# A change to a kernel

A Trainium2 kernel in Tile for eight cores. Each change is traced through the code before it is run; then its result is given, and at the end why.

## The inputs

From the reference program:

~~~python
kernel_name = 'mk_adaln_d1_jaxref_r8_b23a58'
~~~

The reference program's inputs, by name, type and shape, before any split over the cores:

~~~text
L0_attn_x: bfloat16 [2, 2048, 128]
L0_attn_Wi: bfloat16 [384, 128]
L0_attn_conv_w: bfloat16 [192, 1, 4]
L0_attn_conv_b: bfloat16 [192]
L0_attn_Wg: bfloat16 [384, 192]
L0_attn_bg: bfloat16 [384]
L0_attn_forget_base: bfloat16 [192]
L0_attn_Wo: bfloat16 [128, 192]
L0_ffn_centroids: bfloat16 [8, 128]
L0_ffn_ln_g: bfloat16 [8, 128]
L0_ffn_ln_b: bfloat16 [8, 128]
L0_ffn_w1: bfloat16 [8, 128, 512]
L0_ffn_b1: bfloat16 [8, 512]
L0_ffn_w2: bfloat16 [8, 512, 128]
L0_ffn_b2: bfloat16 [8, 128]
L0_c: bfloat16 [2, 128]
L0_wmod: bfloat16 [128, 768]
~~~

## The kernel

This version passes the check below.

~~~python
import math
import ml_dtypes
import numpy as np
import concourse.bass as bass
import concourse.tile as tile
from concourse import mybir
from concourse.libnrt import ArmIdentity
from concourse.kernels.custom_comms.operand import get_peer_info
F32 = mybir.dt.float32
F16 = mybir.dt.float16
I32 = mybir.dt.int32
BF = mybir.dt.bfloat16
AF = mybir.ActivationFunctionType
OP = mybir.AluOpType
ENG = mybir.EngineType
GROUPS = [list(range(8))]
D = 128
HID = 192
NT = 4
E = 8
FF = 512
EPS = 1e-5
WARM0 = 8
WARM1 = 0
WARM2 = 6
def input_shard_spec():
    return {
        "L0_attn_x": ("core_a", ("core_b", "hbm"), None),
        "L0_c": ("core_a", None),
    }
def _core_table():
    t = np.zeros((8, 128, 20), np.float32)
    for r in range(8):
        t[r, :, 0] = 0.0 if r % 4 == 0 else 1.0
        t[r, :, 1] = 0.0 if r % 4 == 3 else 1.0
        if r > 0:
            t[r, :, 2 + r - 1] = 1.0
            for j in range(3):
                t[r, 3 * (r - 1) + j, 16 + j] = 1.0
    return t.reshape(1024, 20)
def _consts_b():
    t = np.zeros((128, 288), np.float32)
    t[:, 0:128] = np.eye(128)
    t[:, 128:256] = np.triu(np.ones((128, 128)), 1)
    t[:, 256:288] = np.tile(np.arange(8) - 16, 4)[None, :]
    return t.astype(ml_dtypes.bfloat16)
def _consts_16():
    return np.eye(128, dtype=np.float16)
def _consts_f():
    t = np.zeros((128, 298), np.float32)
    t[:, 296] = np.arange(128) * 128 - 2048
    t[:, 297] = t[:, 296] + 127
    t[:, 0:8] = np.arange(8)[None, :] * 128 + np.arange(128)[:, None] - 2048
    t[:, 8:40] = np.tile(np.arange(8, 0, -1), 4)[None, :]
    t[:, 40:168] = np.eye(128)
    t[:, 168:296] = np.eye(128) - 1.0 / 128
    return t
def kernel(tc, ins, outs):
    nc = tc.nc
    x_in = ins["L0_attn_x"]
    Wi, conv_w, conv_b = ins["L0_attn_Wi"], ins["L0_attn_conv_w"], ins["L0_attn_conv_b"]
    Wg, bg, fb, Wo = ins["L0_attn_Wg"], ins["L0_attn_bg"], ins["L0_attn_forget_base"], ins["L0_attn_Wo"]
    cent, ln_g, ln_b = ins["L0_ffn_centroids"], ins["L0_ffn_ln_g"], ins["L0_ffn_ln_b"]
    w1, b1, w2, b2 = ins["L0_ffn_w1"], ins["L0_ffn_b1"], ins["L0_ffn_w2"], ins["L0_ffn_b2"]
    c_in, wmod_in = ins["L0_c"], ins["L0_wmod"]
    out = outs[0]
    core_d = nc.inline_tensor(_core_table(), name="core_c")
    cb_d = nc.inline_tensor(_consts_b(), name="consts_b")
    c16_d = nc.inline_tensor(_consts_16(), name="consts_16")
    iota_d = nc.inline_tensor((np.arange(1024) - 2048).astype(np.float16).reshape(1, 1024), name="iota_c")
    cf_d = nc.inline_tensor(_consts_f(), name="consts_f")
    sb_cm = tc.sbuf_pool(name="sb", bufs=1)
    ps_cm = tc.psum_pool(name="ps", bufs=1)
    with sb_cm as sb, ps_cm as ps, tc.manual_schedule(engines={ENG.PE, ENG.DVE, ENG.Activation, ENG.Pool}):
        V, A, T, G = nc.vector, nc.scalar, nc.tensor, nc.gpsimd
        def S(shape, dt, name):
            return sb.tile(shape, dt, name=name)
        def P(shape, dt, name, tag, bufs):
            return ps.tile(shape, dt, name=name, tag=tag, bufs=bufs)
        xf = x_in[:, :, :].flatten_outer_dims()
        DV = (0, 1, 3, 5, 7)
        x_sb = S([128, NT, D], BF, "x_sb")
        xhs = S([3, D], BF, "xhs")
        xh = S([24, D], BF, "xh")
        core = S([128, 20], F32, "core")
        c_col = S([128, 1], BF, "c_col")
        rf = S([3, 64], BF, "rf")
        rb = S([9, 128], BF, "rb")
        wi = S([128, 4, D], BF, "wi")
        cwb = S([128, HID, 4], BF, "cwb")
        wmod = S([128, 6 * D], BF, "wmod")
        wg = S([128, 3, HID], BF, "wg")
        wo = S([128, HID], BF, "wo")
        cstb = S([128, 288], BF, "cstb")
        id16 = S([128, 128], F16, "id16")
        iota = S([128, 1024], F16, "iota")
        cstf = S([128, 298], F32, "cstf")
        cg = S([24, D], BF, "cg")
        b1r = S([8, FF], BF, "b1r")
        b2r = S([8, D], BF, "b2r")
        w1_sb = S([128, E, FF], BF, "w1_sb")
        w2_sb = S([128, E, 4, D], BF, "w2_sb")
        epsc = S([128, 1], F32, "epsc")
        pre0 = S([128, 1], F32, "pre0")
        V.memset(epsc[:], EPS)
        ecol = S([128, 1], F32, "ecol")
        V.memset(ecol[:], math.e)
        zb = S([128, 512], BF, "zb")
        V.memset(zb[:], 0.0)
        one6 = S([128, 1], F32, "one6")
        V.memset(one6[:], 1.0 + 1e-6)
        st = S([128, NT + 1, 6], F32, "st")
        mv = S([128, NT + 1, 2], F32, "mv")
        pay = S([128, 4], F32, "pay")
        V.memset(pay[:], 0.0)
        onesb = S([128, 128], BF, "onesb")
        V.memset(onesb[:], 1.0)
        wgT_t = S([128, 384], F16, "wgT_t")
        V.memset(wgT_t[:], 0.0)
        z16 = S([128, 128], F16, "z16")
        V.memset(z16[:], 0.0)
        b2g = S([128, D], BF, "b2g")
        b2x = S([8, D], BF, "b2x")
        bz = S([128, 5, 4, 8], BF, "bz")
        allo = [S([128, 7, 2 * D], BF, "allo%d" % i) for i in range(2)]
        V.memset(allo[0][:], 0.0)
        dmy = P([128, 512], F32, "dmy", "y", 1)
        with nc.allow_non_contiguous_dma(reason="small parameter columns"):
            wiv = Wi[:, :].rearrange("(g r) d -> r g d", r=HID)
            wgv = Wg[:, :].rearrange("(g r) d -> r g d", r=HID)
            A.activation(pre0[:], epsc[:], AF.Sqrt)
            nc.sync.dma_start(out=x_sb[:], in_=xf[:, :].rearrange("(p i) d -> p i d", i=NT))
            nc.sync.dma_start(out=xhs[:], in_=xf[509:512, :])
            A.dma_start(out=c_col[:], in_=c_in[0, :].unsqueeze(1))
            A.dma_start(out=wi[:, 0:4:2, :], in_=wiv[0:128])
            A.dma_start(out=wi[0:64, 1:4:2, :], in_=wiv[128:192])
            pid_s = nc.sync.partition_id()
            nc.sync.dma_start(out=core[:], in_=core_d[bass.ds(pid_s * 128, 128), :])
            nc.sync.dma_start(out=wg[:, 0:2, :], in_=wgv[0:128])
            nc.sync.dma_start(out=wg[0:64, 2, :], in_=wgv[128:192, 0])
            nc.sync.dma_start(out=wg[64:128, 2, :], in_=wgv[128:192, 1])
            G.dma_start(out=cstb[:], in_=cb_d[:, :])
            G.dma_start(out=wmod[:, 0:384], in_=wmod_in[:, 0:384])
            G.dma_start(out=cwb[:].rearrange("p h k -> p (h k)"), in_=conv_w[:, :, :].rearrange("h o k -> o (h k)").broadcast_to((128, HID * 4)))
            with tc.collective(replica_groups=GROUPS, shared_outs=[xh[:]], sems=1, stream="halo") as cc:
                (recv,) = cc.sems
                inc = cc.remote_dma_broadcast_einops(xh[:], xhs[:], remote_sem=recv, repeat="R p f -> S (R p) f")
                cc.wait_inc(recv, inc, acquire=[xh[:]])
            nsc = S([128, 1], F32, "nsc")
            ex = S([128, 1], F32, "ex")
            V.bn_stats(out=st[:, 0, :], in_=x_sb[:, 0, :])
            V.bn_stats(out=st[:, 1, :], in_=x_sb[:, 1, :])
            V.tensor_scalar(nsc[:], c_col[:], -1.0, 80.0, op0=OP.mult, op1=OP.min)
            V.bn_stats(out=st[:, 2, :], in_=x_sb[:, 2, :])
            V.bn_stats(out=st[:, 3, :], in_=x_sb[:, 3, :])
            for i in range(NT):
                V.bn_aggr(out=mv[:, i, :], in_=st[:, i, :])
            G.tensor_tensor(ex[:], ecol[:], nsc[:], OP.pow)
            A.copy(allo[1][:], zb[:, 0:256].unsqueeze(1).broadcast_to((128, 7, 256)))
            nc.sync.dma_start(out=rb[0:3].rearrange("a (r b) -> a r b", r=2), in_=conv_b[:].rearrange("(a b) -> a b", b=64).unsqueeze(1).broadcast_to((3, 2, 64)))
            nc.sync.dma_start(out=rb[3:9].rearrange("a (r b) -> a r b", r=2), in_=bg[:].rearrange("(a b) -> a b", b=64).unsqueeze(1).broadcast_to((6, 2, 64)))
            nc.sync.dma_start(out=rf[:], in_=fb[:].rearrange("(a b) -> a b", b=64))
            nc.sync.dma_start(out=cstf[:], in_=cf_d[:, :])
            nc.sync.dma_start(out=wmod[:, 384:768], in_=wmod_in[:, 384:768])
            nc.sync.dma_start(out=wo[:], in_=Wo[:, :])
            nc.sync.dma_start(out=cg[0:8], in_=cent[:, :])
            nc.sync.dma_start(out=cg[8:16], in_=ln_g[:, :])
            nc.sync.dma_start(out=cg[16:24], in_=ln_b[:, :])
            w1v = w1[:, :, :].rearrange("e d f -> d e f")
            nc.sync.dma_start(out=w1_sb[:, 0:4, :], in_=w1v[:, 0:4, :])
            nc.sync.dma_start(out=w1_sb[:, 4:8, :], in_=w1v[:, 4:8, :])
            nc.sync.dma_start(out=id16[:], in_=c16_d[:, :])
            nc.sync.dma_start(out=b1r[:], in_=b1[:, :])
            nc.sync.dma_start(out=b2r[:], in_=b2[:, :])
            nc.sync.dma_start(out=w2_sb[:], in_=w2[:, :, :].rearrange("e (f c) d -> f e c d", c=4))
            nc.sync.dma_start(out=iota[:], in_=iota_d[:, :].broadcast_to((128, 1024)))
        identb = cstb[:, 0:128]
        utri = cstb[:, 128:256]
        ebase = cstb[:, 256:288]
        ident = cstf[:, 40:168]
        cmat = cstf[:, 168:296]
        def warm(n, src=None):
            for _ in range(n):
                if src is None:
                    T.matmul(dmy[:], zb[:, 0:128], zb[:], start=True, stop=True)
                else:
                    T.matmul(dmy[:], z16[:], src, start=True, stop=True)
        def tr(dst, src, k):
            T.transpose(dst, src, identb[0:k, 0:k])
        warm(WARM0)
        sg = S([128, 1], F32, "sg")
        shl = S([128, 2], BF, "shl")
        wiP = P([128, 4, 128], BF, "wiP", "t", 2)
        for a in (2, 0):
            tr(wiP[:, a, :], wi[:, a, :], 128)
        for a in (3, 1):
            for q in range(2):
                tr(wiP[:, a, q * 64:q * 64 + 64], wi[0:64, a, :], 64)
        sd1 = S([128, NT + 1], F32, "sd1")
        A.activation(sd1[:, 0:NT], mv[:, 0:NT, 1], AF.Sqrt, bias=epsc[:])
        wiT = S([128, 4 * 128], F16, "wiT")
        A.copy(wiT[:], wiP[:].rearrange("p a b -> p (a b)"))
        modp = P([128, 6, 2], F32, "modp", "t", 2)
        uTm = S([128, 4, 128], F16, "uTm")
        uTt = S([128, 4, 128], F16, "uTt")
        def tap_m(eng, k):
            eng.tensor_tensor(uTm[:, k, :], wiT[:, 256:384], cwb[:, 0:128, k], OP.mult)
        tap_m(G, 0)
        for k in (3, 2, 1, 0):
            G.tensor_tensor(uTt[:, k, :].rearrange("p (a b) -> p a b", a=2), wiT[:, 384:512].rearrange("p (a b) -> p a b", a=2),
                            cwb[:, 128:192, k].unsqueeze(1).broadcast_to((128, 2, 64)), OP.mult)
        G.memset(b2g[:], 0.0)
        G.memset(bz[:], 0.0)
        modc = S([128, 6], F32, "modc")
        r1 = S([128, NT + 1], F32, "r1")
        V.reciprocal(r1[:, 0:NT], sd1[:, 0:NT])
        ca1 = S([128, 1], F32, "ca1")
        xn = S([128, NT, D], BF, "xn")
        xnh = S([24, D], F32, "xnh")
        hT = S([128, 3 + 512], F16, "hT")
        xq = [P([128, 256], BF, "xp%d" % j, "m", 4) for j in range(2)]
        xp = [q[:].rearrange("p (a b) -> p a b", b=128) for q in xq]
        colp = P([128, 24], F32, "colp", "z", 1)
        xph = colp[:, 12:15]
        gp = P([128, 384], BF, "gp", "m", 4)
        gp2 = P([64, 384], BF, "gp2", "m", 4)
        small = [lambda: V.reciprocal(sg[:], sg[:]),
                 lambda: V.tensor_tensor(shl[:, 0:1], sg[:], c_col[:], OP.mult),
                 lambda: V.scalar_tensor_tensor(shl[:, 1:2], c_col[:], sg[:], shl[:, 0:1], op0=OP.mult, op1=OP.subtract),
                 lambda: V.bn_stats(out=st[0:24, NT, :], in_=xh[:])]
        V.tensor_scalar(sg[:], ex[:], 1.0, None, op0=OP.add)
        for i in range(NT):
            V.tensor_scalar(xn[:, i, :], x_sb[:, i, :], mv[:, i, 0:1], r1[:, i:i + 1], op0=OP.subtract, op1=OP.mult)
            tr(xq[i // 2][:, (i % 2) * 128:(i % 2) * 128 + 128], xn[:, i, :], 128)
            small[i]()
            if i == 2:
                for j in range(3):
                    T.matmul(modp[:, j, :], wmod[:, j * D:(j + 1) * D], shl[:], start=True, stop=True)
        V.tensor_reduce(out=modc[:, 0:3], in_=modp[:, 0:3], axis=mybir.AxisListType.X, op=OP.add)
        V.bn_aggr(out=mv[0:24, NT, :], in_=st[0:24, NT, :])
        V.tensor_scalar(ca1[:], modc[:, 1:2], 1.0, None, op0=OP.add)
        for a in range(3):
            tr(gp[:, a * 128:(a + 1) * 128], wg[:, a, 0:128], 128)
            tr(gp2[:, a * 128:(a + 1) * 128], wg[:, a, 128:192], 128)
        warm(WARM1)
        tap_m(V, 3)
        hTv = hT[:, 3:515].rearrange("d (p i) -> d i p", i=NT)
        A.activation(hTv[:, 0:2, :], xp[0], AF.Identity, scale=ca1[:], bias=modc[:, 0:1])
        V.tensor_scalar(hTv[:, 2:4, :], xp[1], ca1[:], modc[:, 0:1], op0=OP.mult, op1=OP.add)
        tap_m(V, 2)
        A.activation(sd1[0:24, NT:NT + 1], mv[0:24, NT, 1:2], AF.Sqrt, bias=epsc[0:24])
        tap_m(V, 1)
        wgT_m = S([128, 384], F16, "wgT_m")
        A.copy(wgT_t[0:64], gp2[:])
        ra = S([3, 2, 64], F32, "ra")
        A.activation(ra[:], rf[:].unsqueeze(1).broadcast_to((3, 2, 64)), AF.Softplus)
        A.activation(pre0[:], epsc[:], AF.Tanh)
        colv = S([128, 8], F32, "colv")
        cp3 = colp[:, 0:12].rearrange("p (a b) -> p a b", b=3)
        cv2 = colv[:].rearrange("p (a b) -> p a b", b=2)
        T.matmul(colp[:, 3:12], rb[:], identb[0:9, 0:9], start=True, stop=True)
        V.reciprocal(r1[0:24, NT:NT + 1], sd1[0:24, NT:NT + 1])
        V.tensor_copy(cv2[0:64, 1:4, :], cp3[0:64, 1:4, 0:3:2])
        V.tensor_copy(cv2[64:128, 1:4, :], cp3[64:128, 1:4, 1:3])
        V.tensor_copy(colv[64:128, 5:6], colp[64:128, 11:12])
        ca0 = S([128, 2], F32, "ca0")
        G.tensor_tensor(ca0[:, 0:1], ca1[:], core[:, 0:1], OP.mult)
        G.tensor_tensor(ca0[:, 1:2], modc[:, 0:1], core[:, 0:1], OP.mult)
        V.tensor_scalar(xnh[:], xh[:], mv[0:24, NT, 0:1], r1[0:24, NT:NT + 1], op0=OP.subtract, op1=OP.mult)
        def clampsign(dst, src, shape, nm):
            p = S(shape, F32, nm + "_p")
            n = S(shape, F32, nm + "_n")
            G.tensor_scalar(p[:], src, 0.25, -0.25, op0=OP.max, op1=OP.add)
            G.tensor_scalar(n[:], src, -0.25, None, op0=OP.min)
            G.tensor_scalar(dst, src, 0.0, 0.5, op0=OP.is_ge, op1=OP.mult)
            G.tensor_tensor(p[:], p[:], n[:], OP.add)
            G.tensor_tensor(dst, dst, p[:], OP.add)
        gah = S([128, 1], F32, "gah")
        clampsign(gah[:], modc[:, 2:3], [128, 1], "ga")
        G.tensor_scalar(gah[:], gah[:], 0.5, None, op0=OP.mult)
        wos16 = S([128, 256], F16, "wos16")
        G.tensor_scalar(wos16[:, 0:HID], wo[:], gah[:], None, op0=OP.mult)
        G.tensor_copy(wos16[:, HID:256], wos16[:, 128:HID])
        uP_m = P([128, 512], F32, "uP_m", "m", 4)
        uP_t = P([128, 512], F32, "uP_t", "m", 4)
        gP_m = P([128, 512], F32, "gP_m", "m", 4)
        gP_t = P([128, 512], F32, "gP_t", "m", 4)
        def conv(up_, w, ks=(3, 2, 1, 0)):
            for k in ks:
                T.matmul(up_[:, 3 - k:512], w[:, k, :], hT[:, 3:3 + 512 - (3 - k)], start=(k == 3), stop=(k == 0))
        def conv_halo(up_, w):
            for k in (0, 1, 2):
                T.matmul(up_[:, 0:3 - k], w[:, k, :], hT[:, k:3], start=(k == 0), stop=(k == 2))
        u_m = S([128, 512], F16, "u_m")
        u_t = S([128, 512], F16, "u_t")
        rows = S([128, 3, D], F32, "rows")
        sb_bc = rows[:, 0, :]
        hb = S([128, 3], F32, "hb")
        V.tensor_copy(wgT_m[:], gp[:])
        conv(uP_m, uTm)
        conv(uP_t, uTt, (3, 2))
        T.matmul(xph, xnh[:], core[0:24, 16:19], start=True, stop=True)
        conv(uP_t, uTt, (1, 0))
        V.tensor_scalar(u_m[:], uP_m[:], colv[:, 2:3], None, op0=OP.add)
        V.tensor_scalar(hT[:, 0:3], xph, ca0[:, 0:1], ca0[:, 1:2], op0=OP.mult, op1=OP.add)
        conv_halo(colp[:, 16:19], uTm)
        conv_halo(colp[:, 20:23], uTt)
        V.tensor_scalar(u_t[:], uP_t[:], colv[:, 3:4], None, op0=OP.add)
        V.tensor_scalar(hb[:], colv[:, 4:7], 0.5, None, op0=OP.mult)
        V.tensor_tensor(u_m[:, 0:3], colp[:, 16:19], u_m[:, 0:3], OP.add)
        V.tensor_tensor(u_t[:, 0:3], colp[:, 20:23], u_t[:, 0:3], OP.add)
        modq = dmy[:, 0:6].rearrange("p (a b) -> p a b", b=2)
        for j in range(3, 6):
            T.matmul(modq[:, j - 3, :], wmod[:, j * D:(j + 1) * D], shl[:], start=True, stop=True)
        rowp = P([128, 3, D], F32, "rowp", "t", 2)
        for k in range(2):
            T.matmul(rowp[:].rearrange("p a d -> p (a d)"), shl[:, k:k + 1].broadcast_to((128, 128)), wmod[:, 3 * D:6 * D],
                     start=(k == 0), stop=(k == 1))
        V.tensor_copy(rows[:], rowp[:])
        V.tensor_reduce(out=modc[:, 3:6], in_=modq, axis=mybir.AxisListType.X, op=OP.add)
        fP = [P([128, 512], F32, "fP0", "m", 4), P([128, 512], F32, "fP1", "m", 4), P([128, 512], F32, "fP2", "z", 1)]
        T.matmul(fP[0][:], wgT_m[:, 0:128], u_m[:], start=True, stop=False)
        T.matmul(fP[0][:], wgT_t[:, 0:128], u_t[:], start=False, stop=True)
        T.transpose(colp[:, 0:3], ra[:].rearrange("a b c -> a (b c)"), ident[0:3, 0:3])
        cgp = P([128, 24], BF, "cgp", "t", 2)
        tr(cgp[:], cg[:], 24)
        V.tensor_copy(cv2[0:64, 0:1, :], cp3[0:64, 0:1, 0:3:2])
        V.tensor_copy(cv2[64:128, 0:1, :], cp3[64:128, 0:1, 1:3])
        m4 = S([128, 2], F32, "m4")
        V.tensor_scalar(m4[:], colv[:, 0:2], -4.0, None, op0=OP.mult)
        cgT = S([128, 24], F32, "cgT")
        V.tensor_copy(cgT[:], cgp[:])
        T.matmul(fP[1][:], wgT_m[:, 256:384], u_m[:], start=True, stop=False)
        T.matmul(fP[1][:], wgT_t[:, 256:384], u_t[:], start=False, stop=True)
        T.matmul(fP[2][:], wgT_m[:, 128:256], u_m[:], start=True, stop=False)
        T.matmul(fP[2][:], wgT_t[:, 128:256], u_t[:], start=False, stop=True)
        T.matmul(gP_m[:], wiT[:, 0:128], hT[:, 3:515], start=True, stop=True)
        T.matmul(gP_t[:], wiT[:, 128:256], hT[:, 3:515], start=True, stop=True)
        T0 = S([128, 512], F32, "T0")
        T1 = S([128, 512], F32, "T1")
        T2 = S([128, 512], F16, "T2")
        al_m = S([128, 512], F32, "al_m")
        al_t = S([64, 512], F32, "al_t")
        sT = S([128, 2], F32, "sT")
        A.activation(T0[:], fP[0][:], AF.Tanh, scale=0.5, bias=hb[:, 0:1], accum_out=sT[:, 0:1])
        A.activation(al_m[:], T0[:], AF.Exp, scale=m4[:, 0:1], bias=m4[:, 0:1])
        A.activation(T1[:], fP[1][:], AF.Tanh, scale=0.5, bias=hb[:, 1:2], accum_out=sT[:, 1:2])
        A.activation(al_t[:], T1[0:64, :], AF.Exp, scale=m4[0:64, 1:2], bias=m4[0:64, 1:2])
        a2_m = S([128, 512], F32, "a2_m")
        a2_t = S([64, 512], F32, "a2_t")
        pl = S([128, 2], F32, "pl")
        aT = S([128, 2], F32, "aT")
        gb_bc = S([128, D], F32, "gb_bc")
        clampsign(gb_bc[:], rows[:, 2, :], [128, D], "gb")
        G.tensor_tensor(a2_m[:], al_m[:], al_m[:], OP.mult)
        G.tensor_tensor(a2_t[:], al_t[:], al_t[:], OP.mult)
        lnbT = S([128, 8], BF, "lnbT")
        V.tensor_copy(lnbT[:], cgT[:, 16:24])
        b1x = dmy[:, 0:32].rearrange("p (c e) -> p c e", e=8)
        for c in range(4):
            T.matmul(b1x[:, c, :], b1r[:, c::4], identb[0:8, 0:8], start=True, stop=False)
            for e in range(E):
                T.matmul(b1x[:, c, e:e + 1], w1_sb[:, e, c::4], lnbT[:, e:e + 1], start=False, stop=(e == E - 1))
        sst = S([128, 6], F32, "sst")
        smv = S([128, 2], F32, "smv")
        V.bn_stats(out=sst[:], in_=sb_bc)
        V.bn_aggr(out=smv[:], in_=sst[:])
        vse = S([128, 1], F32, "vse")
        V.tensor_scalar(vse[:], smv[:, 1:2], EPS, None, op0=OP.add)
        rm = S([128, 138], F32, "rm")
        rw = S([128, 10], F32, "rw")
        wcol = S([128, 1], F32, "wcol")
        G.tensor_scalar(wcol[:], modc[:, 4:5], 1.0, None, op0=OP.add)
        G.tensor_scalar(rw[:, 0:8], cgT[:, 0:8], wcol[:], None, op0=OP.mult)
        G.tensor_scalar(rw[:, 8:9], modc[:, 3:4], smv[:, 0:1], wcol[:], op0=OP.subtract, op1=OP.mult)
        G.tensor_scalar(rw[:, 8:9], rw[:, 8:9], 2.0 / D, None, op0=OP.mult)
        G.tensor_scalar(rw[:, 9:10], wcol[:], 1.0 / D, None, op0=OP.mult)
        xt_t = S([64, 512], F16, "xt_t")
        w1s = S([128, E, FF], BF, "w1s")
        def scale_w1(es):
            for e in es:
                V.tensor_scalar(w1s[:, e, :], w1_sb[:, e, :], cgT[:, 8 + e:9 + e], None, op0=OP.mult)
        scale_w1(range(0, 4))
        Ah_m = S([128, 2, 512], F16, "Ah_m")
        Ac_m, hl_m = Ah_m[:, 0, :], Ah_m[:, 1, :]
        hA_t = S([128, 512], F16, "hA_t")
        iu_m = S([128, 512], F16, "iu_m")
        iu_t = S([64, 512], F16, "iu_t")
        V.scalar_tensor_tensor(pl[:], sT[:], 512.0, m4[:], op0=OP.add, op1=OP.mult)
        A.activation(aT[:], pl[:], AF.Exp)
        A.activation(T2[:], fP[2][:], AF.Tanh, scale=0.5, bias=hb[:, 2:3])
        V.tensor_tensor_scan(Ac_m, al_m[:], zb[:], 1.0, OP.mult, OP.add)
        V.scalar_tensor_tensor(iu_t[:], T1[64:128, :], 1.0, u_t[64:128, :], op0=OP.add, op1=OP.mult)
        V.scalar_tensor_tensor(iu_m[:], T2[:], 1.0, u_m[:], op0=OP.add, op1=OP.mult)
        b1s = S([128, 4, 8], F32, "b1s")
        b1sb = S([128, E, 4], BF, "b1sb")
        nb1 = S([128, E, 4], F32, "nb1")
        V.tensor_copy(b1s[:], b1x)
        V.tensor_copy(b1sb[:].rearrange("p e c -> p c e"), b1s[:])
        V.tensor_scalar(nb1[:], b1sb[:], -1.0, None, op0=OP.mult)
        V.tensor_scalar(pay[:, 0:1], aT[:, 0:1], core[:, 1:2], None, op0=OP.mult)
        V.tensor_scalar(pay[64:128, 2:3], aT[0:64, 1:2], core[64:128, 1:2], None, op0=OP.mult)
        woT = S([128, 256], F16, "woT")
        rmps = S([128, 18], F32, "rmps")
        be_m = S([128, 512], F16, "be_m")
        be_t = S([64, 512], F16, "be_t")
        A.activation(be_m[:], a2_m[:], AF.Sqrt, scale=-1.0, bias=one6[:])
        A.activation(be_t[:], a2_t[:], AF.Sqrt, scale=-1.0, bias=one6[0:64])
        G.tensor_tensor(xt_t[:], iu_t[:], be_t[:], OP.mult)
        xt_m = S([128, 512], F16, "xt_m")
        G.tensor_scalar(rm[:, 0:128], rows[:, 1, :], 1.0, None, op0=OP.add)
        G.tensor_tensor(rm[:, 0:128], rm[:, 0:128], cmat, OP.mult)
        G.tensor_tensor(b2g[0:8], b2r[:], gb_bc[0:8], OP.mult)
        for e in (0, 1, 3, 5, 7, 2, 4, 6):
            G.tensor_tensor(w2_sb[:, e], w2_sb[:, e], gb_bc[:].unsqueeze(1).broadcast_to((128, 4, D)), OP.mult)
        V.tensor_tensor(xt_m[:], iu_m[:], be_m[:], OP.mult)
        V.tensor_tensor_scan(hl_m, al_m[:], xt_m[:], 0.0, OP.mult, OP.add)
        V.tensor_tensor_scan(hA_t[0:64, :], al_t[:], xt_t[:], 0.0, OP.mult, OP.add)
        g_m = S([128, 512], F16, "g_m")
        g_t = S([128, 512], F16, "g_t")
        A.activation(g_m[:], gP_m[:], AF.Gelu)
        A.activation(g_t[:], gP_t[:], AF.Gelu)
        rmp = P([128, 18], F32, "rmp", "t", 2)
        T.matmul(rmp[:, 0:10], cmat, rw[:], start=True, stop=True)
        T.matmul(rmp[:, 10:18], modc[:, 3:4].broadcast_to((128, 128)), cgT[:, 0:8], start=True, stop=True)
        wop = P([128, 256], F16, "wop", "t", 2)
        T.transpose(wop[:, 0:128], wos16[:, 0:128], id16[:])
        T.transpose(wop[:, 128:256], wos16[:, 128:256], id16[:])
        A.copy(woT[:], wop[:])
        A.copy(rmps[:], rmp[:])
        A.copy(rm[:, 128:138], rmps[:, 0:10])
        A.activation(pre0[:], epsc[:], AF.Sqrt)
        warm(4, hl_m)
        V.tensor_scalar(pay[:, 1:2], hl_m[:, 511:512], core[:, 1:2], None, op0=OP.mult)
        V.tensor_scalar(pay[64:128, 3:4], hA_t[0:64, 511:512], core[64:128, 1:2], None, op0=OP.mult)
        rec = S([128, 8, 4], F32, "rec")
        with tc.collective(replica_groups=GROUPS, shared_outs=[rec[:]], sems=1, stream="carry") as cc:
            (recv,) = cc.sems
            inc = cc.remote_dma_broadcast_einops(rec[:], pay[:], remote_sem=recv, repeat="R p f -> S p R f")
            cc.wait_inc(recv, inc, acquire=[rec[:]])
        gh_m = S([128, 512], F16, "gh_m")
        gA_m = S([128, 512], F16, "gA_m")
        ght = S([128, 512], F16, "ght")
        V.tensor_tensor(gh_m[:], g_m[:], hl_m, OP.mult)
        V.tensor_tensor_scan(hA_t[64:128, :], al_t[:], zb[0:64, :], 1.0, OP.mult, OP.add)
        V.tensor_tensor(gA_m[:], g_m[:], Ac_m, OP.mult)
        V.tensor_tensor(ght[:], g_t[:], hA_t[:], OP.mult)
        for e in range(4, 6):
            A.activation(w1s[:, e, :], w1_sb[:, e, :], AF.Copy, scale=cgT[:, 8 + e:9 + e])
        def tk(t, i):
            return t[:].rearrange("c (p i) -> c p i", i=NT)[:, :, i]
        zT = P([128, NT, 128], F32, "zT", "m", 4)
        def perm(t):
            return t[:].rearrange("c (p i) -> c i p", i=NT)
        zP = [P([128, 2, D], F32, "zP0", "z", 1), P([128, 2, D], F32, "zP1", "m", 4)]
        for j in range(2):
            T.matmul(zP[j][:], identb, x_sb[:, 2 * j:2 * j + 2, :], start=True, stop=False)
            for q in range(2):
                T.matmul(zP[j][:, q, :], tk(gh_m, 2 * j + q), woT[:, 0:128], start=False, stop=False)
        T.matmul(zT[:], woT[:, 0:128], perm(gh_m), start=True, stop=False)
        for i in range(NT):
            T.matmul(zT[:, i, :], x_sb[:, i, :], identb, start=False, stop=False)
        pre = S([128, 2, 8], F32, "pre")
        for j in range(2):
            V.tensor_tensor_scan(pre[:, j], rec[:, :, 2 * j], rec[:, :, 2 * j + 1], 0.0, OP.mult, OP.add)
        hin = S([128, 2], F32, "hin")
        hj = S([128, 2, 8], F32, "hj")
        for j in range(2):
            V.scalar_tensor_tensor(hj[:, j], pre[:, j], 1.0, core[:, 2:10], op0=OP.mult, op1=OP.mult, accum_out=hin[:, j:j + 1])
        woh = S([128, D], F16, "woh")
        V.tensor_scalar(woh[:], woT[:, 0:128], hin[:, 0:1], None, op0=OP.mult)
        V.tensor_scalar(woT[64:128, 128:256], woT[64:128, 128:256], hin[64:128, 1:2], None, op0=OP.mult)
        for k, e in enumerate(DV):
            V.tensor_copy(bz[:, k, :, e], b1sb[:, e, :])
        scale_w1(range(6, 8))
        T.matmul(zT[:], woh[:], perm(gA_m), start=False, stop=False)
        T.matmul(zT[:], woT[:, 128:256], perm(ght), start=False, stop=True)
        for j in range(2):
            for q in range(2):
                T.matmul(zP[j][:, q, :], tk(gA_m, 2 * j + q), woh[:], start=False, stop=False)
            for q in range(2):
                T.matmul(zP[j][:, q, :], tk(ght, 2 * j + q), woT[:, 128:256], start=False, stop=(q == 1))
        zTs = S([128, NT, 128], F32, "zTs")
        A.copy(zTs[:, 0:2, :], zT[:, 0:2, :])
        A.copy(zTs[:, 2:4, :], zT[:, 2:4, :])
        def z(i):
            return zP[i // 2][:, i % 2, :]
        x1 = S([128, NT, D], F32, "x1")
        st2 = S([128, NT, 6], F32, "st2")
        mv2 = S([128, NT, 2], F32, "mv2")
        sd2 = S([128, NT], F32, "sd2")
        r2 = S([128, NT], F32, "r2")
        aP = [P([128, 2, 138], F32, "aP%d" % j, "m", 4) for j in range(2)]
        for i in range(NT):
            T.matmul(aP[i // 2][:, i % 2, :], zTs[:, i, :], rm[:], start=True, stop=True)
        bxp = P([8, D], F32, "bxp", "t", 2)
        for k, e in enumerate(DV):
            for c in range(4):
                T.matmul(bxp[:], bz[:, k, c, :], w2_sb[:, e, c, :], start=(k == 0 and c == 0), stop=(k == 4 and c == 3))
        for i in range(NT):
            V.bn_stats(out=st2[:, i, :], in_=z(i))
            if i:
                V.bn_aggr(out=mv2[:, i - 1, :], in_=st2[:, i - 1, :])
        cm = S([128, NT, 10], F32, "cm")
        V.bn_aggr(out=mv2[:, 3, :], in_=st2[:, 3, :])
        V.tensor_copy(cm[:, 0:2, :], aP[0][:, :, 128:138])
        A.activation(sd2[:], mv2[:, :, 1], AF.Sqrt, bias=epsc[:])
        ea2 = S([128, NT], F32, "ea2")
        sqj = S([128, 128], F32, "sqj")
        for i in range(2):
            A.activation(sqj[:], aP[i // 2][:, i % 2, 0:D], AF.Square, scale=float(D) ** -0.5, accum_out=ea2[:, i:i + 1])
        V.reciprocal(r2[:], sd2[:])
        V.tensor_copy(cm[:, 2:4, :], aP[1][:, :, 128:138])
        for i in range(2, 4):
            A.activation(sqj[:], aP[i // 2][:, i % 2, 0:D], AF.Square, scale=float(D) ** -0.5, accum_out=ea2[:, i:i + 1])
        ma2 = S([128, NT], F32, "ma2")
        aff = S([128, NT, E], F32, "aff")
        mu3 = S([128, NT], F32, "mu3")
        mx = S([128, NT], F32, "mx")
        h2 = S([128, NT, D], F32, "h2")
        ohb = S([128, NT, E], BF, "ohb")
        xn3 = S([128, NT, D], BF, "xn3")
        r3 = S([128, NT], F32, "r3")
        t3 = S([128, NT], F32, "t3")
        slm = S([128, NT, E], F32, "slm")
        slot = S([128, NT], F32, "slot")
        sd3 = S([128, NT], F32, "sd3")
        nmr = S([128, NT], F32, "nmr")
        cnts = S([128, E], F32, "cnts")
        slot16 = S([128, NT], F16, "slot16")
        def mod2(i):
            V.scalar_tensor_tensor(h2[:, i, :], aP[i // 2][:, i % 2, 0:D], r2[:, i:i + 1], sb_bc, op0=OP.mult, op1=OP.add)
        V.tensor_tensor(aff[:], cm[:, :, 0:8], r2[:].unsqueeze(2).broadcast_to((128, NT, E)), OP.mult)
        V.tensor_tensor(ma2[:], cm[:, :, 9], cm[:, :, 9], OP.mult)
        V.tensor_tensor(mu3[:], cm[:, :, 9], r2[:], OP.mult)
        V.tensor_tensor(aff[:], aff[:], rmps[:, 10:18].unsqueeze(1).broadcast_to((128, NT, E)), OP.add)
        V.tensor_scalar(mu3[:], mu3[:], smv[:, 0:1], None, op0=OP.add)
        for j in range(2):
            A.copy(x1[:, 2 * j:2 * j + 2, :], zP[j][:])
        V.tensor_reduce(out=mx[:], in_=aff[:], axis=mybir.AxisListType.X, op=OP.max)
        V.tensor_tensor(t3[:], ea2[:], ma2[:], OP.subtract)
        V.tensor_tensor(ohb[:], aff[:], mx[:].unsqueeze(2).broadcast_to((128, NT, E)), OP.is_ge)
        ohf = ohb[:].rearrange("p i e -> p (i e)")
        slp = P([128, 40], F32, "slp", "y", 1)
        T.matmul(slp[:, 0:32], onesb[:], ebase, start=True, stop=False)
        T.matmul(slp[:, 0:32], utri, ohf, start=False, stop=False)
        T.matmul(slp[:, 8:32], onesb[:], ohf[:, 0:24], start=False, stop=False)
        T.matmul(slp[:, 16:32], onesb[:], ohf[:, 0:16], start=False, stop=False)
        T.matmul(slp[:, 24:32], onesb[:], ohf[:, 0:8], start=False, stop=True)
        for i in range(NT):
            T.matmul(slp[:, 32:40], onesb[:], ohb[:, i, :], start=(i == 0), stop=(i == NT - 1))
        dm2 = P([128, 512], F32, "dm2", "t", 2)
        for _ in range(4):
            T.matmul(dm2[:], zb[:, 0:128], zb[:], start=True, stop=True)
        V.tensor_tensor(t3[:], t3[:], r2[:], OP.mult)
        mod2(0)
        V.tensor_tensor(t3[:], t3[:], cm[:, :, 8], OP.add)
        V.tensor_tensor(t3[:], t3[:], r2[:], OP.mult)
        A.activation(sd3[:], t3[:], AF.Sqrt, bias=vse[:])
        mod2(1)
        V.tensor_tensor(slm[:], slp[:, 0:32].rearrange("p (i e) -> p i e", i=NT), ohb[:], OP.mult)
        V.reciprocal(r3[:], sd3[:])
        V.tensor_reduce(out=slot[:], in_=slm[:], axis=mybir.AxisListType.X, op=OP.min)
        V.tensor_copy(cnts[:], slp[:, 32:40])
        V.scalar_tensor_tensor(nmr[:], mu3[:], -1.0, r3[:], op0=OP.mult, op1=OP.mult)
        V.tensor_copy(slot16[:], slot[:])
        gh2 = S([128, NT, D], F32, "gh2")
        res = S([128, NT, D], F32, "res")
        alp = S([128, NT], F32, "alp")
        ea = S([128, NT], F32, "ea")
        cnt = S([128, 1], I32, "cnt")
        xs = S([128, 1024], BF, "xs")
        xsP = [P([128, 512], F32, "xsP", "t", 2) for h in range(2)]
        srP = P([128, 512], F32, "srP", "z", 1)
        for i in range(NT):
            T.matmul(srP[:, i * 128:(i + 1) * 128], slot16[:, i:i + 1].broadcast_to((128, 128)), id16[:],
                     start=True, stop=True)
        for h in range(2):
            for i in range(NT):
                pm = sb.tile([128, 512], BF, name="pm", bufs=8)
                (G if h == 1 and i == NT - 1 else V).tensor_scalar(pm[:], iota[:, h * 512:(h + 1) * 512], slot[:, i:i + 1], None, op0=OP.is_equal)
                if h == 0 and i < 2:
                    mod2(2 + i)
                if h == 0 and i == 3:
                    V.tensor_tensor(b2x[:], bxp[:], b2g[0:8], OP.add)
                if h == 0:
                    A.activation(xn3[:, i, :], h2[:, i, :], AF.Identity, scale=r3[:, i:i + 1], bias=nmr[:, i:i + 1])
                T.matmul(xsP[h][:], xn3[:, i, :], pm[:], start=(i == 0), stop=(i == NT - 1))
            if h == 0:
                A.copy(xs[:, 0:512], xsP[0][:])
        sr = S([128, 512], F16, "sr")
        G.tensor_tensor(gh2[:], h2[:], gb_bc[:].unsqueeze(1).broadcast_to((128, NT, D)), OP.mult)
        G.tensor_tensor(res[:], gh2[:], x1[:], OP.add)
        V.tensor_copy(sr[:], srP[:])
        A.activation(ea[:], mx[:], AF.Tanh, scale=0.5)
        A.copy(xs[:, 512:1024], xsP[1][:])
        ohd8 = S([8, 512], F16, "ohd8")
        ohT = S([8, 512], BF, "ohT")
        pts = [S([128, 512], BF, "pt%d" % e) for e in range(E)]
        ys = S([128, E, D], BF, "ys")
        hps, hcs, ysP = {}, {}, {}
        def up(e):
            hps[e] = P([128, 4, 128], F32, "hp", "m", 4)
            for c in range(4):
                T.matmul(hps[e][:, c, :], w1s[:, e, c::4], xs[:, e * 128:(e + 1) * 128], start=True, stop=True)
        def relu(e):
            hcs[e] = sb.tile([128, 4, 128], BF, name="hc", bufs=8)
            if e in DV:
                V.tensor_tensor(hcs[e][:], hps[e][:], nb1[:, e, :].unsqueeze(2).broadcast_to((128, 4, 128)), OP.max)
            else:
                for c in range(4):
                    A.activation(hcs[e][:, c, :], hps[e][:, c, :], AF.Relu, bias=b1s[:, c, e:e + 1])
        def down(e):
            k = e // 2
            if e % 2 == 0:
                ysP[k] = P([128, 2, D], F32, "ysP", "t", 2)
            for c in range(4):
                T.matmul(ysP[k][:, e % 2, :], hcs[e][:, c, :], w2_sb[:, e, c, :], start=(c == 0), stop=(c == 3))
            if e % 2:
                (V.tensor_copy if k == 2 else A.copy)(ys[:, 2 * k:2 * k + 2, :], ysP[k][:])
        def pt(e):
            V.tensor_scalar(pts[e][:], sr[:], cstf[:, e:e + 1], None, op0=OP.is_equal)
        oP = [P([128, 2, D], F32, "oP0", "z", 1), P([128, 2, D], F32, "oP1", "y", 1)]
        def back(i, es, last):
            for e in es:
                T.matmul(oP[i // 2][:, i % 2, :], pts[e][:, i * 128:(i + 1) * 128], ys[:, e, :], start=False,
                         stop=(last and e == es[-1] and i % 2 == 1))
        for e in (7, 6, 5):
            G.tensor_scalar(pts[e][:], sr[:], cstf[:, e:e + 1], None, op0=OP.is_equal)
        V.tensor_scalar(ohd8[:], sr[0:8], cstf[0:8, 296:297], cstf[0:8, 297:298], op0=OP.max, op1=OP.min)
        up(0)
        relu(0)
        up(1)
        relu(1)
        up(2)
        relu(2)
        up(3)
        V.tensor_tensor(ohT[:], ohd8[:], sr[0:8], OP.is_equal)
        relu(3)
        down(0)
        up(4)
        relu(4)
        pt(0)
        pt(1)
        down(1)
        up(5)
        pt(2)
        pt(3)
        relu(5)
        down(2)
        up(6)
        down(3)
        relu(6)
        up(7)
        relu(7)
        for i in range(NT):
            T.matmul(oP[i // 2][:, i % 2, :], ohT[:, i * 128:(i + 1) * 128], b2x[:], start=(i % 2 == 0), stop=False)
        down(4)
        for i in range(NT):
            back(i, (0, 1, 2, 3), False)
        pt(4)
        V.tensor_scalar(alp[:], ea[:], 0.5, 0.5, op0=OP.mult, op1=OP.add)
        V.tensor_reduce(out=cnt[:], in_=cnts[:], axis=mybir.AxisListType.X, op=OP.max)
        down(5)
        down(6)
        down(7)
        for i in range(NT):
            back(i, (4, 5), False)
        for i in range(NT):
            back(i, (6, 7), True)
        cmax = nc.values_load(cnt[0:1, 0:1], min_val=0, max_val=512)
        with tc.If(cmax > 128):
            x3p = P([128, NT, 128], BF, "x3p", "t", 2)
            for i in range(NT):
                tr(x3p[:, i, :], xn3[:, i, :], 128)
            x3T = S([128, NT * 128], BF, "x3T")
            nc.vector.tensor_copy(x3T[:], x3p[:].rearrange("d i p -> d (i p)"))
            ohd = S([128, NT, E], F32, "ohd")
            V.tensor_tensor(ohd[:], ohb[:], cstf[:, 8:40].rearrange("p (i e) -> p i e", i=NT), OP.mult)
            m2 = S([128, NT], F32, "m2")
            V.tensor_reduce(out=m2[:], in_=ohd[:], axis=mybir.AxisListType.X, op=OP.max)
            ohb32 = S([128, NT, E], F32, "ohb32")
            V.tensor_tensor(ohb32[:], ohd[:], m2[:].unsqueeze(2).broadcast_to((128, NT, E)), OP.is_equal)
            acc = S([128, NT, D], F32, "acc")
            nc.vector.memset(acc[:], 0.0)
            for e in range(E):
                hcs = []
                for c in range(4):
                    hp = P([128, 512], F32, "hpd", "m", 4)
                    nc.tensor.matmul(hp[:], w1s[:, e, c::4], x3T[:], start=True, stop=True)
                    hc = sb.tile([128, 512], BF, name="hcd", bufs=4)
                    nc.vector.tensor_scalar(hc[:], hp[:], b1s[:, c, e:e + 1], 0.0, op0=OP.add, op1=OP.max)
                    hcs.append(hc)
                op_ = P([128, NT, D], F32, "op_", "t", 2)
                for i in range(NT):
                    for c in range(4):
                        nc.tensor.matmul(op_[:, i, :], hcs[c][:, i * 128:(i + 1) * 128], w2_sb[:, e, c, :],
                                         start=(c == 0), stop=False)
                    nc.tensor.matmul(op_[:, i, :], identb[:, e:e + 1].broadcast_to((128, 128)), b2g[:], start=False, stop=True)
                for i in range(NT):
                    nc.vector.scalar_tensor_tensor(acc[:, i, :], op_[:, i, :], ohb32[:, i, e:e + 1], acc[:, i, :],
                                                   op0=OP.mult, op1=OP.add)
            for j in range(2):
                V.tensor_copy(oP[j][:], acc[:, 2 * j:2 * j + 2, :])
        fins = [S([128, 2, D], BF, "fin%d" % i) for i in range(2)]
        for i in range(NT):
            V.scalar_tensor_tensor(fins[i // 2][:, i % 2, :], oP[i // 2][:, i % 2, :], alp[:, i:i + 1], res[:, i, :], op0=OP.mult, op1=OP.add)
        place = {}
        for k in range(128):
            a = ArmIdentity(k, n=128)
            place[a.logical] = a.pa
        pieces = [(j, h) for j in range(2) for h in range(2)]
        with tc.collective(replica_groups=GROUPS, shared_outs=[a[:] for a in allo], sems=4, stream="gather") as cc:
            recvs = cc.sems
            for arm in tc.SwitchCoreId([ENG.Pool], n=128):
                r = arm.logical % 8
                base = arm.logical - r
                if r == 0:
                    cc.wait_entry_barrier(synchronizes=[a[:] for a in allo])
                    total = 0
                    for q in range(1, 8):
                        total += bin(get_peer_info(place[base + q], arm.pa).peer_dma_mask).count("1")
                    for n, (j, h) in enumerate(pieces):
                        cc.wait_inc(recvs[n], total, acquire=[allo[j][h * 64:h * 64 + 64]])
                else:
                    pi = get_peer_info(arm.pa, place[base])
                    for n, (j, h) in enumerate(pieces):
                        cc.remote_dma(allo[j][h * 64:h * 64 + 64, r - 1, :], fins[j][h * 64:h * 64 + 64].rearrange("p i d -> p (i d)"),
                                      remote_sem=recvs[n], pid=pi.peer_pid, routing_id=pi.peer_routing_id,
                                      dma_engine_mask=pi.peer_dma_mask)
        ov = out[:, :, :].flatten_outer_dims().rearrange("(r p i) d -> p r i d", p=128, i=NT)
        for j in range(2):
            A.dma_start(out=ov[:, 0, 2 * j:2 * j + 2, :], in_=fins[j][:])
        for j, h in pieces:
            nc.sync.dma_start(out=ov[h * 64:h * 64 + 64, 1:8, 2 * j:2 * j + 2, :],
                              in_=allo[j][h * 64:h * 64 + 64].rearrange("p r (i d) -> p r i d", d=D))
~~~

## The check

Each version is built for the chip and then run in the instruction-level simulator with its race detector on. The run must end, and the outputs must be finite and agree with the reference within bounds. A version can fail by a data race, a semaphore race, a deadlock, NaN or inf, wrong values, a read of memory that it has not written, or a refusal by the build. The simulator fills memory that was never written with NaN and refuses most reads of bytes that still belong to an earlier tile. Tile gives a tile its slot at its first write; tiles of one tag take their slots in the order in which the code first writes them, while other ready work may be reordered; a deadlock over slots is found when the kernel is built.

## Change 1, to the kernel above

~~~diff
--- before.py
+++ after.py
@@ -216,7 +216,8 @@
         V.reciprocal(r1[:, 0:NT], sd1[:, 0:NT])
         ca1 = S([128, 1], F32, "ca1")
         xn = S([128, NT, D], BF, "xn")
-        xnh = S([24, D], F32, "xnh")
+        xnh = S([24, D], F16, "xnh")
+        sel = S([24, 3], F16, "sel")
         hT = S([128, 3 + 512], F16, "hT")
         xq = [P([128, 256], BF, "xp%d" % j, "m", 4) for j in range(2)]
         xp = [q[:].rearrange("p (a b) -> p a b", b=128) for q in xq]
@@ -264,6 +265,7 @@
         V.tensor_copy(cv2[64:128, 1:4, :], cp3[64:128, 1:4, 1:3])
         V.tensor_copy(colv[64:128, 5:6], colp[64:128, 11:12])
         ca0 = S([128, 2], F32, "ca0")
+        G.tensor_copy(sel[:], core[0:24, 16:19])
         G.tensor_tensor(ca0[:, 0:1], ca1[:], core[:, 0:1], OP.mult)
         G.tensor_tensor(ca0[:, 1:2], modc[:, 0:1], core[:, 0:1], OP.mult)
         V.tensor_scalar(xnh[:], xh[:], mv[0:24, NT, 0:1], r1[0:24, NT:NT + 1], op0=OP.subtract, op1=OP.mult)
@@ -299,16 +301,25 @@
         V.tensor_copy(wgT_m[:], gp[:])
         conv(uP_m, uTm)
         conv(uP_t, uTt, (3, 2))
-        T.matmul(xph, xnh[:], core[0:24, 16:19], start=True, stop=True)
+        T.matmul(xph, xnh[:], sel[:], start=True, stop=True)
         conv(uP_t, uTt, (1, 0))
         V.tensor_scalar(u_m[:], uP_m[:], colv[:, 2:3], None, op0=OP.add)
         V.tensor_scalar(hT[:, 0:3], xph, ca0[:, 0:1], ca0[:, 1:2], op0=OP.mult, op1=OP.add)
         conv_halo(colp[:, 16:19], uTm)
         conv_halo(colp[:, 20:23], uTt)
         V.tensor_scalar(u_t[:], uP_t[:], colv[:, 3:4], None, op0=OP.add)
+        hcor = S([128, 8], F16, "hcor")
+        V.tensor_copy(hcor[:], colp[:, 16:24])
         V.tensor_scalar(hb[:], colv[:, 4:7], 0.5, None, op0=OP.mult)
-        V.tensor_tensor(u_m[:, 0:3], colp[:, 16:19], u_m[:, 0:3], OP.add)
-        V.tensor_tensor(u_t[:, 0:3], colp[:, 20:23], u_t[:, 0:3], OP.add)
+        fP = [P([128, 512], F32, "fP0", "m", 4), P([128, 512], F32, "fP1", "m", 4), P([128, 512], F32, "fP2", "z", 1)]
+        GC = (0, 256, 128)
+        def fmain(k):
+            T.matmul(fP[k][:], wgT_m[:, GC[k]:GC[k] + 128], u_m[:], start=True, stop=False)
+        def frest(k):
+            T.matmul(fP[k][:], wgT_t[:, GC[k]:GC[k] + 128], u_t[:], start=False, stop=False)
+            T.matmul(fP[k][:, 0:3], wgT_m[:, GC[k]:GC[k] + 128], hcor[:, 0:3], start=False, stop=False)
+            T.matmul(fP[k][:, 0:3], wgT_t[:, GC[k]:GC[k] + 128], hcor[:, 4:7], start=False, stop=True)
+        fmain(0)
         modq = dmy[:, 0:6].rearrange("p (a b) -> p a b", b=2)
         for j in range(3, 6):
             T.matmul(modq[:, j - 3, :], wmod[:, j * D:(j + 1) * D], shl[:], start=True, stop=True)
@@ -316,11 +327,9 @@
         for k in range(2):
             T.matmul(rowp[:].rearrange("p a d -> p (a d)"), shl[:, k:k + 1].broadcast_to((128, 128)), wmod[:, 3 * D:6 * D],
                      start=(k == 0), stop=(k == 1))
+        frest(0)
         V.tensor_copy(rows[:], rowp[:])
         V.tensor_reduce(out=modc[:, 3:6], in_=modq, axis=mybir.AxisListType.X, op=OP.add)
-        fP = [P([128, 512], F32, "fP0", "m", 4), P([128, 512], F32, "fP1", "m", 4), P([128, 512], F32, "fP2", "z", 1)]
-        T.matmul(fP[0][:], wgT_m[:, 0:128], u_m[:], start=True, stop=False)
-        T.matmul(fP[0][:], wgT_t[:, 0:128], u_t[:], start=False, stop=True)
         T.transpose(colp[:, 0:3], ra[:].rearrange("a b c -> a (b c)"), ident[0:3, 0:3])
         cgp = P([128, 24], BF, "cgp", "t", 2)
         tr(cgp[:], cg[:], 24)
@@ -330,10 +339,12 @@
         V.tensor_scalar(m4[:], colv[:, 0:2], -4.0, None, op0=OP.mult)
         cgT = S([128, 24], F32, "cgT")
         V.tensor_copy(cgT[:], cgp[:])
-        T.matmul(fP[1][:], wgT_m[:, 256:384], u_m[:], start=True, stop=False)
-        T.matmul(fP[1][:], wgT_t[:, 256:384], u_t[:], start=False, stop=True)
-        T.matmul(fP[2][:], wgT_m[:, 128:256], u_m[:], start=True, stop=False)
-        T.matmul(fP[2][:], wgT_t[:, 128:256], u_t[:], start=False, stop=True)
+        fmain(1)
+        frest(1)
+        fmain(2)
+        frest(2)
+        V.tensor_tensor(u_m[:, 0:3], hcor[:, 0:3], u_m[:, 0:3], OP.add)
+        V.tensor_tensor(u_t[:, 0:3], hcor[:, 4:7], u_t[:, 0:3], OP.add)
         T.matmul(gP_m[:], wiT[:, 0:128], hT[:, 3:515], start=True, stop=True)
         T.matmul(gP_t[:], wiT[:, 128:256], hT[:, 3:515], start=True, stop=True)
         T0 = S([128, 512], F32, "T0")
@@ -380,7 +391,6 @@
         def scale_w1(es):
             for e in es:
                 V.tensor_scalar(w1s[:, e, :], w1_sb[:, e, :], cgT[:, 8 + e:9 + e], None, op0=OP.mult)
-        scale_w1(range(0, 4))
         Ah_m = S([128, 2, 512], F16, "Ah_m")
         Ac_m, hl_m = Ah_m[:, 0, :], Ah_m[:, 1, :]
         hA_t = S([128, 512], F16, "hA_t")
@@ -390,16 +400,12 @@
         A.activation(aT[:], pl[:], AF.Exp)
         A.activation(T2[:], fP[2][:], AF.Tanh, scale=0.5, bias=hb[:, 2:3])
         V.tensor_tensor_scan(Ac_m, al_m[:], zb[:], 1.0, OP.mult, OP.add)
+        V.tensor_tensor_scan(hA_t[64:128, :], al_t[:], zb[0:64, :], 1.0, OP.mult, OP.add)
         V.scalar_tensor_tensor(iu_t[:], T1[64:128, :], 1.0, u_t[64:128, :], op0=OP.add, op1=OP.mult)
         V.scalar_tensor_tensor(iu_m[:], T2[:], 1.0, u_m[:], op0=OP.add, op1=OP.mult)
         b1s = S([128, 4, 8], F32, "b1s")
         b1sb = S([128, E, 4], BF, "b1sb")
         nb1 = S([128, E, 4], F32, "nb1")
-        V.tensor_copy(b1s[:], b1x)
-        V.tensor_copy(b1sb[:].rearrange("p e c -> p c e"), b1s[:])
-        V.tensor_scalar(nb1[:], b1sb[:], -1.0, None, op0=OP.mult)
-        V.tensor_scalar(pay[:, 0:1], aT[:, 0:1], core[:, 1:2], None, op0=OP.mult)
-        V.tensor_scalar(pay[64:128, 2:3], aT[0:64, 1:2], core[64:128, 1:2], None, op0=OP.mult)
         woT = S([128, 256], F16, "woT")
         rmps = S([128, 18], F32, "rmps")
         be_m = S([128, 512], F16, "be_m")
@@ -415,6 +421,11 @@
             G.tensor_tensor(w2_sb[:, e], w2_sb[:, e], gb_bc[:].unsqueeze(1).broadcast_to((128, 4, D)), OP.mult)
         V.tensor_tensor(xt_m[:], iu_m[:], be_m[:], OP.mult)
         V.tensor_tensor_scan(hl_m, al_m[:], xt_m[:], 0.0, OP.mult, OP.add)
+        V.tensor_copy(b1s[:], b1x)
+        V.tensor_copy(b1sb[:].rearrange("p e c -> p c e"), b1s[:])
+        V.tensor_scalar(nb1[:], b1sb[:], -1.0, None, op0=OP.mult)
+        V.tensor_scalar(pay[:, 0:1], aT[:, 0:1], core[:, 1:2], None, op0=OP.mult)
+        V.tensor_scalar(pay[64:128, 2:3], aT[0:64, 1:2], core[64:128, 1:2], None, op0=OP.mult)
         V.tensor_tensor_scan(hA_t[0:64, :], al_t[:], xt_t[:], 0.0, OP.mult, OP.add)
         g_m = S([128, 512], F16, "g_m")
         g_t = S([128, 512], F16, "g_t")
@@ -442,10 +453,10 @@
         gA_m = S([128, 512], F16, "gA_m")
         ght = S([128, 512], F16, "ght")
         V.tensor_tensor(gh_m[:], g_m[:], hl_m, OP.mult)
-        V.tensor_tensor_scan(hA_t[64:128, :], al_t[:], zb[0:64, :], 1.0, OP.mult, OP.add)
         V.tensor_tensor(gA_m[:], g_m[:], Ac_m, OP.mult)
         V.tensor_tensor(ght[:], g_t[:], hA_t[:], OP.mult)
-        for e in range(4, 6):
+        scale_w1(range(0, 1))
+        for e in (3, 4, 5):
             A.activation(w1s[:, e, :], w1_sb[:, e, :], AF.Copy, scale=cgT[:, 8 + e:9 + e])
         def tk(t, i):
             return t[:].rearrange("c (p i) -> c p i", i=NT)[:, :, i]
@@ -472,7 +483,7 @@
         V.tensor_scalar(woT[64:128, 128:256], woT[64:128, 128:256], hin[64:128, 1:2], None, op0=OP.mult)
         for k, e in enumerate(DV):
             V.tensor_copy(bz[:, k, :, e], b1sb[:, e, :])
-        scale_w1(range(6, 8))
+        scale_w1((1, 2, 6))
         T.matmul(zT[:], woh[:], perm(gA_m), start=False, stop=False)
         T.matmul(zT[:], woT[:, 128:256], perm(ght), start=False, stop=True)
         for j in range(2):
@@ -503,6 +514,7 @@
                 V.bn_aggr(out=mv2[:, i - 1, :], in_=st2[:, i - 1, :])
         cm = S([128, NT, 10], F32, "cm")
         V.bn_aggr(out=mv2[:, 3, :], in_=st2[:, 3, :])
+        scale_w1((7,))
         V.tensor_copy(cm[:, 0:2, :], aP[0][:, :, 128:138])
         A.activation(sd2[:], mv2[:, :, 1], AF.Sqrt, bias=epsc[:])
         ea2 = S([128, NT], F32, "ea2")
~~~

### Trace

1. The hunks, in order.
 - a: `xnh` becomes F16 [24,128]; new `sel` F16 [24,3].
 - b: GpSimd copies `core[0:24,16:19]` into `sel`.
 - c: the `xph` matmul takes `sel`; new `hcor` F16 [128,8] is copied from `colp[:,16:24]`; the halo adds into `u_m`/`u_t` leave this place; `fP` and its tags m/m/z are declared earlier; `fmain(0)` is issued.
 - d: `frest(0)` goes after the `rowp` matmuls.
 - e: `fmain`/`frest` for 1 and 2, then the halo adds from `hcor`.
 - f: `scale_w1(range(0,4))` is removed.
 - g: the `hA_t[64:128]` scan moves up; the `b1s`/`b1sb`/`nb1`/`pay` lines move below the `hl_m` scan.
 - h: `w1s` experts are redistributed: 0; 3, 4, 5; 1, 2, 6; 7.

2. Hunks a and b. `core` is F32 in SBUF, filled by `nc.sync.dma_start(out=core[:], ...)`. The copy to F16 is SBUF to SBUF on GpSimd, with no PSUM operand. The selector holds only 0 and 1, exact in F16. `sel` is written in full, 24 partitions by 3 columns, before the PE reads it. `xnh` is normalized data of order one, written in full by the `tensor_scalar`. Both matmul operands are now F16 with K = 24, and the output `colp[:,12:15]` stays F32. Sound.

3. Hunk c, the new copy: `V.tensor_copy(hcor[:], colp[:, 16:24])`. Which of `colp` columns 16 to 23 have been written? Every writer of `colp` in the printed code:
 - `T.matmul(colp[:, 3:12], rb[:], ...)`: columns 3 to 11.
 - `xph = colp[:, 12:15]`: columns 12 to 14.
 - `conv_halo(colp[:, 16:19], uTm)`: inside, `up_[:, 0:3 - k]` for k = 0, 1, 2 covers columns 16-18, 16-17, 16.
 - `conv_halo(colp[:, 20:23], uTt)`: columns 20-22, 20-21, 20.
 - `T.transpose(colp[:, 0:3], ...)`: columns 0 to 2, later.
 Columns 15, 19 and 23 have no writer. The copy spans eight columns, so it reads 19 and 23 on all 128 partitions.

4. Could something else have filled columns 19 and 23? `colp` has tag "z" with `bufs` 1, and it is the first tile of that tag to be written; `fP2`, `zP0`, `srP` and `oP0` follow it. No memset touches it. The warm-up matmuls write `dmy`, tag "y", a different live tile. The start flag of the matmuls in this bank clears status bits over the bank, not data, and leaves unaddressed bytes as they were (the Trainium skill, PSUM page). So those bytes are unwritten when the copy reads them. The removed lines read `colp[:, 16:19]` and `colp[:, 20:23]` separately and left both gaps out.

5. Does the unwritten content spread? `hcor[:,3]` and `hcor[:,7]` receive it. The later readers are `hcor[:, 0:3]` and `hcor[:, 4:7]`, in `frest` and in the two adds. Neither includes 3 or 7, so the output values would not depend on them. The read itself, however, is of never-written memory, which the check names as a failure. It is unconditional and on every core.

6. Values of the regrouped product. `fmain(k)` starts the group over all 512 columns from `u_m` before its halo correction; `frest(k)` adds `u_t`, then adds the corrections into columns 0 to 2 only, through the same weights. The sum equals the weights times the corrected inputs, up to F16 rounding. `GC = (0, 256, 128)` matches the old slices for gates 0, 1, 2. Each `fP` has its own bank, so no second start flag cuts into an open group.

7. Slots of tag m, four buffers. First-write order is `uP_m`, `uP_t`, `fP0`, `fP1`, `gP_m`, `gP_t`, as before. `fP0` and `fP1` need the slots of `gp` and `gp2`, whose readers `V.tensor_copy(wgT_m[:], gp[:])` and `A.copy(wgT_t[0:64], gp2[:])` come earlier and need nothing from the `fP` tiles. `fP2` needs `colp` free; the last `colp` reads are the two `cv2` copies ahead of it. No cycle appears.

8. The in-place adds. `V.tensor_tensor(u_m[:, 0:3], hcor[:, 0:3], u_m[:, 0:3], OP.add)` now overwrites what the PE reads in `fmain(0..2)`. Can it overtake them? The adds follow `frest(2)` in the trace, and the tracked write-after-read makes VectorE hold until those matmuls finish. The PE waits only for VectorE work that is ahead of the adds. `iu_t` and `iu_m` read the corrected columns after the adds on VectorE. Ordered.

9. Hunk g. `b1x` lives in `dmy`; the next writer is `warm(4, hl_m)`, still below the moved `b1s` copy, so the copy gets the biases first. `pay` is written before the carry broadcast, and `aT` is ready far above. The `hA_t[64:128]` scan needs `al_t` and `zb`, both complete there, and is read by `ght` later.

10. Hunk h. The experts written are {0}, {3,4,5}, {1,2,6}, {7}: all eight once, and all before `up(0)`. `cgT` is long since written.

11. Weighing: slots, ordering, arithmetic and coverage close. The one finding is step 3, a VectorE read of two PSUM columns that no instruction has written, certain on every schedule and early in the run. The forecast is that the simulator stops on this read of unwritten memory; a NaN reported on the way into `hcor` is the alternative description of the same event.

Verdict before the run: it reads memory that it has not written, or goes out of bounds (chance of passing: 6 in 100).

### Result

The version read memory that it had not written, or went out of bounds.

~~~text
concourse.bass_interp.WorkerFailure: Worker process crashed during simulation: 1 (exit code 1), 2 (exit code 1), 3 (exit code 1), 4 (exit code 1), 5 (exit code 1), 6 (exit code 1), 7 (exit code 1), 8 (exit code 1)
Worker 1 raised RuntimeError: Attempt to read data for psum tensor colp_239 (id: 6) accessed memory that's partially uninitialized
(The other workers' errors are in this exception's `raised`, and on stderr.)
~~~

## Trying a fix

Step 3 found it: the message's "psum tensor colp_239" is `colp`, and "partially uninitialized" fits columns 19 and 23, read by `V.tensor_copy(hcor[:], colp[:, 16:24])`. The copy needs only columns 16 to 18 and 20 to 22; a view taking three of each four omits both gaps.

~~~diff
--- before.py
+++ after.py
@@ -310,5 +310,5 @@
         V.tensor_scalar(u_t[:], uP_t[:], colv[:, 3:4], None, op0=OP.add)
         hcor = S([128, 8], F16, "hcor")
-        V.tensor_copy(hcor[:], colp[:, 16:24])
+        V.tensor_copy(hcor[:].rearrange("p (a b) -> p a b", b=4)[:, :, 0:3], colp[:, 16:24].rearrange("p (a b) -> p a b", b=4)[:, :, 0:3])
         V.tensor_scalar(hb[:], colv[:, 4:7], 0.5, None, op0=OP.mult)
         fP = [P([128, 512], F32, "fP0", "m", 4), P([128, 512], F32, "fP1", "m", 4), P([128, 512], F32, "fP2", "z", 1)]
~~~

The view reads exactly the six columns that `conv_halo` wrote. Columns 3 and 7 of `hcor` stay unwritten, but every reader takes `0:3` or `4:7`. No tile or byte is added, and the order on VectorE is unchanged. What remains is a second fault hidden by the early stop, in the regrouped `fP` sums, the moved scan or the redistributed `w1s` scaling; recounted, each is ordered and covered, so a pass is likely. Chance of passing: 91 in 100.

The patched version passed the check.

The run confirms that the unwritten columns were the fault and that no second one lay behind it in the simulator; the patched version was not run on a chip. The patch cures the read: columns 19 and 23 are no longer touched. It gives up no part of the change and adds no order. Two separate copies, of `colp[:, 16:19]` and of `colp[:, 20:23]`, would also do. The hunks passed together, so none is proven alone.

## Why change 1 failed

The rule that decides the case comes from the check: a VectorE copy may read only memory that has been written, whether or not its result is used later. Before the change, the two adds read `colp[:, 16:19]` and `colp[:, 20:23]` in separate instructions, each as wide as its halo, so the gaps were never touched.

A chip would not be harmed by this read: columns 3 and 7 of `hcor` had no reader, and VectorE handles each element separately. The Trainium skill's PSUM page says that stale data simply remains readable.

The trace in hindsight. The forecast before the first run was right. Steps 3 and 4 decided it, by listing the writers of `colp` and excluding any other source for the two columns. Step 5 holds as well: the bad bytes reach no result.

Recounted, the halo widths of 3, 2 and 1 columns, the gate offsets 0, 256, 128 and the eight `w1s` experts hold. Column 15 is also unwritten, as step 3 says, but lies outside the copy.

The patched version keeps the regrouped matmuls, the late halo adds, the moved scan and the redistributed `w1s` experts. Its pass bears out steps 6 to 10 together, for the check. Step 11's alternative of a reported NaN did not occur; the simulator refused the read.

To carry over. When narrow reads of SBUF or PSUM are merged into one wider read, list what each earlier writer covers and check that every element in the wider span has been written by then, also an element whose value nothing uses.
